# A change to a kernel

A Trainium2 kernel in Tile for eight cores. Each change is traced through the code before it is run; then its result is given, and at the end why.

## The inputs

From the reference program:

~~~python
kernel_name = 'mk_hybrid_d1_jaxref_r8_0e3858'
~~~

The reference program's inputs, by name, type and shape, before any split over the cores:

~~~text
L0_attn_a_hidden_states: bfloat16 [4, 1024, 128]
L0_attn_a_Wq: bfloat16 [128, 128]
L0_attn_a_bq: bfloat16 [128]
L0_attn_a_Wk: bfloat16 [128, 128]
L0_attn_a_bk: bfloat16 [128]
L0_attn_a_Wv: bfloat16 [128, 128]
L0_attn_a_bv: bfloat16 [128]
L0_attn_a_Wo: bfloat16 [128, 128]
L0_attn_a_bo: bfloat16 [128]
L0_attn_b_Wq: bfloat16 [128, 128]
L0_attn_b_bq: bfloat16 [128]
L0_attn_b_Wk: bfloat16 [128, 128]
L0_attn_b_bk: bfloat16 [128]
L0_attn_b_Wv: bfloat16 [128, 128]
L0_attn_b_bv: bfloat16 [128]
L0_attn_b_Wo: bfloat16 [128, 128]
L0_attn_b_bo: bfloat16 [128]
L0_ffn_gate_w: bfloat16 [32, 128]
L0_ffn_gate_bias: bfloat16 [32]
L0_ffn_expert_gate: bfloat16 [32, 64, 128]
L0_ffn_expert_up: bfloat16 [32, 64, 128]
L0_ffn_expert_down: bfloat16 [32, 128, 64]
L0_ffn_shared_gate: bfloat16 [128, 128]
L0_ffn_shared_up: bfloat16 [128, 128]
L0_ffn_shared_down: bfloat16 [128, 128]
~~~

## The kernel

This version passes the check below. Parts that the changes do not touch are left out, as marked.

~~~python
from contextlib import ExitStack
import numpy as np
import ml_dtypes
import concourse.bass as bass
import concourse.tile as tile
from concourse import mybir
from concourse.libnrt import (
    PhysicalAddress,
    get_dma_mask_from_physical,
    logical_to_physical_core_id,
)
from concourse.kernels.custom_comms.operand import DstId, remote_transfer
F32 = mybir.dt.float32
F32R = mybir.dt.float32r
BF16 = mybir.dt.bfloat16
F16 = mybir.dt.float16
I32 = mybir.dt.int32
ACT = mybir.ActivationFunctionType
ALU = mybir.AluOpType
AX = mybir.AxisListType
NC = 8
S, E = 1024, 128
OWN = 512
LH, RH = 25, 9
NK = LH + OWN + RH
QB = 86
NB = 6
SCALE = 8.0 ** -0.5
NEG = -1e30
SAFE = 60.0
def input_shard_spec():
    return {"L0_attn_a_hidden_states": (("core_a", "core_b"), None, None)}
def _block(b):
    nq = min(QB, OWN - QB * b)
    return nq, nq + LH + RH
# ... lines 36 to 48 left out
def _window_table():
    i = (np.arange(2)[:, None, None] * OWN + np.arange(OWN)[None, :, None])
    j = i - LH + np.arange(LH + RH + 1)[None, None, :]
    cs = i // 10 * 10
    ok = ((j >= cs) & (j < np.minimum(cs + 10, S))) | ((j >= i - 25) & (j < cs))
    ok &= (j >= 0) & (j < S)
    return np.where(ok, 0.0, NEG).reshape(2, 8, 64 * (LH + RH + 1)).astype(ml_dtypes.bfloat16)
def _const_f32():
    c = np.zeros((128, 148), np.float32)
    c[:, :128] = np.eye(128)
    for j in range(4):
        c[:, 128 + j] = (np.arange(128) // 8) % 4 == j
    c[:, 132:] = np.arange(128)[:, None] // 8 == np.arange(16)
    return c
def kernel(tc, ins, outs):
# ... lines 64 to 66 left out
    V, A, P, T = nc.vector, nc.scalar, nc.gpsimd, nc.tensor
# ... lines 68 to 73 left out
    with (
        nc.allow_low_precision(reason="fp16/bf16 operands with fp32 accumulation"),
        nc.allow_non_contiguous_dma(reason="small bias loads"),
        tc.tile_pool(name="const", bufs=1) as cp,
        tc.tile_pool(name="work", bufs=2) as wp,
        tc.tile_pool(name="big", bufs=1) as bp,
        tc.tile_pool(name="rot3", bufs=3) as rp,
        tc.tile_pool(name="epool", bufs=5) as ep,
        tc.tile_pool(name="dram", bufs=2, space=bass.MemoryType.DRAM) as dp,
        tc.tile_pool(name="ps_s", bufs=3, space=bass.MemoryType.PSUM) as pss,
        tc.tile_pool(name="ps_m", bufs=1, space=bass.MemoryType.PSUM) as psm,
        tc.tile_pool(name="ps_a", bufs=1, space=bass.MemoryType.PSUM) as psa,
        ExitStack() as ctx,
    ):
        xs = bp.tile([128, OWN], F16, name="xs")
        xr = bp.tile([128, OWN], F16, name="xr")
        gas = [bp.tile([128, 8, 2, E], BF16, name=f"ga{hx}") for hx in range(2)]
        ctx.enter_context(tc.manual_schedule())
        xo = cp.tile([128, 4, E], BF16, name="xo")
# ... lines 93 to 95 left out
        xh = cp.tile([LH + RH, E], BF16, name="xh")
        cf = cp.tile([128, 148], F32, name="cf")
# ... lines 98 to 101 left out
        nhalf = cp.tile([128, 8], F32, name="nhalf")
        V.memset(nhalf[:], -0.5)
        idb = cp.tile([128, 128], BF16, name="idb")
        hblk = cp.tile([128, 16], BF16, name="hblk")
        ones = cp.tile([16, 128], F32, name="ones")
        V.memset(ones[:], 1.0)
        consts = cp.tile([128, 2], F32, name="consts")
# ... lines 109 to 114 left out
        def load_w(eng, k):
            w = cp.tile([g(k).shape[0], 128], BF16, name=k + "_n")
            eng.dma_start(out=w[:], in_=g(k)[:, :])
            wn[k] = w
# ... lines 119 to 121 left out
        mk = cp.tile([128, NB, 128], BF16, name="mk")
# ... lines 123 to 125 left out
        bcol_b = cp.tile([128, 4], BF16, name="bcol_b")
        bcols = ("attn_a_bq", "attn_a_bv", "attn_b_bq", "attn_b_bk")
        nc.sync.dma_start(out=bcol_b[:, 0:1], in_=g(bcols[0])[:].unsqueeze(1))
        brow = cp.tile([128, 3, 128], BF16, name="brow")
        brows = ("attn_a_bo", "attn_b_bo", "attn_b_bv")
        dperm = dp.tile([16, 128, 2, 64], BF16, name="dperm")
# ... lines 132 to 134 left out
        egT = cp.tile([128, 16, 128], BF16, name="egT")
        nc.sync.dma_start_transpose(
            egT[:].rearrange("p e i -> p (e i)"), g("ffn_expert_gate").rearrange("e i h -> (e i) h"))
        euT = cp.tile([128, 16, 128], BF16, name="euT")
        nc.sync.dma_start_transpose(
            euT[:].rearrange("p e i -> p (e i)"), g("ffn_expert_up").rearrange("e i h -> (e i) h"))
        edT = cp.tile([128, 16, 128], BF16, name="edT")
        nc.sync.dma_start_transpose(
            edT[:].rearrange("p e h -> p (e h)"), dperm[:].rearrange("e h s i -> (e h) (s i)"))
        gb_b = cp.tile([128, 32], BF16, name="gb_b")
        def late_loads():
            load_w(nc.gpsimd, small[3])
            nc.gpsimd.dma_start(out=bcol_b[:, 1:2], in_=g(bcols[1])[:].unsqueeze(1))
            nc.gpsimd.dma_start(out=brow[:, 0], in_=g(brows[0])[:].unsqueeze(0).to_broadcast([128, 128]))
            for k in small[4:]:
                load_w(nc.gpsimd, k)
            for i, k in list(enumerate(brows))[1:]:
                nc.gpsimd.dma_start(out=brow[:, i], in_=g(k)[:].unsqueeze(0).to_broadcast([128, 128]))
            nc.gpsimd.dma_start(out=gb_b[:], in_=g("ffn_gate_bias")[:].unsqueeze(0).to_broadcast([128, 32]))
            for i in range(2, 4):
                nc.gpsimd.dma_start(out=bcol_b[:, i:i + 1], in_=g(bcols[i])[:].unsqueeze(1))
        def transpose_w(keys, dts):
            ps = psm.tile([128, 512], F32, name="m")
            pb = ps[:].bitcast(BF16)
            for i, k in enumerate(keys):
                n = g(k).shape[0]
                T.transpose(pb[:, 128 * i:128 * i + n], wn[k][:], idb[:n, :n])
            for i, (k, dt) in enumerate(zip(keys, dts)):
                n = g(k).shape[0]
                w = cp.tile([128, n], dt, name=k)
                V.tensor_copy(w[:], pb[:, 128 * i:128 * i + n])
                wT[k] = w
        def ln_stats(src, n, t):
            st = wp.tile([128, 4, 6], F32, name="ln_st")
            mv = wp.tile([128, 4, 2], F32, name="ln_mv", bufs=4)
            for i in range(t):
                V.bn_stats(st[:n, i], src[:n, i])
            for i in range(t):
                V.bn_aggr(mv[:n, i], st[:n, i])
            rr = wp.tile([128, 4], F32, name="ln_rr", bufs=4)
            P.tensor_scalar(rr[:n, :t], mv[:n, :t, 1], 1e-5, 1.0, ALU.add, ALU.mult)
            P.tensor_tensor(rr[:n, :t], rr[:n, :t], nhalf[:n, :t], ALU.pow)
            return mv, rr
        def ln_apply(dst, src, n, t, mvrr):
            mv, rr = mvrr
            for i in range(t):
                V.tensor_scalar(dst[:n, i], src[:n, i], mv[:n, i, 0:1], rr[:n, i:i + 1],
                                ALU.subtract, ALU.mult)
        def safe_heads(sq_q, sq_k, bank):
# ... lines 184 to 187 left out
            mx = wp.tile([128, 2, 16], F32, name="sh_mx")
# ... lines 189 to 195 left out
            m2 = wp.tile([16, 2], F32, name="sh_m2")
            V.tensor_reduce(m2[:], ps[0:16, 0:256].rearrange("h (a t) -> h a t", a=2), axis=AX.X, op=ALU.max)
            ok = wp.tile([16, 1], F32, name="sh_ok")
            V.tensor_scalar(ok[:], m2[:, 0:1], m2[:, 1:2], SAFE * SAFE, ALU.mult, ALU.is_le)
            yield
            ps = bank()
            T.matmul(ps[:, 0:1], lhsT=ones[:], rhs=ok[:], start=True, stop=True)
            bad = wp.tile([128, 1], I32, name="sh_bad")
            V.tensor_scalar(bad[:], ps[:, 0:1], 15.5, None, ALU.is_lt)
            yield bad
        def when(bad):
            v = P.value_load(bad[0:1, 0:1], min_val=0, max_val=1)
            for arm in tc.Switch({mybir.EngineType.Pool: v}, 2):
                if arm == 1:
                    yield
        def gexp(x):
            P.tensor_tensor(x, consts[:, 0:1].unsqueeze(2).to_broadcast(list(x.shape)), x, ALU.pow)
        def ginv(x):
            P.tensor_tensor(x, x, consts[:, 1:2].to_broadcast(list(x.shape)), ALU.pow)
        def fold(x, n, tmp=None):
            while n > 1:
                h = n // 2
                lo, hi = (x[tuple([slice(None)] * (len(x.shape) - 1) + [sl])] for sl in (slice(0, h), slice(n - h, n)))
                if tmp is not None:
                    d, m = (t[tuple([slice(None)] * (len(x.shape) - 1) + [slice(0, h)])] for t in tmp)
                    P.tensor_tensor(d, lo, hi, ALU.subtract)
                    P.tensor_scalar(m, d, 0.0, None, ALU.is_gt)
                    P.tensor_tensor(lo, lo, m, ALU.mult)
                    P.tensor_scalar(m, d, 0.0, None, ALU.is_le)
                    P.tensor_tensor(hi, hi, m, ALU.mult)
                P.tensor_tensor(lo, lo, hi, ALU.add)
                n -= h
        def strided(a, *dims):
            return bass.AP(a.tensor, a.offset, [a.ap[0], *dims])
        def small_ps():
            return psm.tile([128, 512], F32, name="m")
        def slot_ps():
            return pss.tile([128, 2, 512], F32, name="s")[:, 0]
        def moe_pre(xin, hx, bank=small_ps):
            src = xin[:, 2 * hx:2 * hx + 2]
            st = ln_stats(src, 128, 2)
            yield
            xl = wp.tile([128, 2, E], F32, name="xl_m")
            ln_apply(xl, src, 128, 2, st)
            ps = bank()
            for t in range(2):
                T.transpose(ps[:, 128 * t:128 * t + 128], xl[:, t], ident)
            xT32 = wp.tile([128, 2, 256], F32, name="xT32")[:, 0]
            V.tensor_copy(xT32, ps[:, 0:256])
            xT16 = wp.tile([128, 256], F16, name="xT16")
            A.copy(xT16[:], ps[:, 0:256])
            yield xT16
            pl = bank()
            for t in range(2):
                T.matmul(pl[:, 32 * t:32 * t + 32], lhsT=xT32[:, 128 * t:128 * t + 128], rhs=gw[:],
                         start=True, stop=True, skip_group_check=True)
            th = wp.tile([128, 2, 32], F32, name="th")
            A.activation(th[:].rearrange("p t e -> p (t e)"), pl[:, 0:64], ACT.Tanh, scale=0.5)
            yield
            ch = wp.tile([128, 2, 32], F32, name="ch")
            V.scalar_tensor_tensor(out=ch[:], in0=th[:], scalar=0.5,
                                   in1=gbh[:].unsqueeze(1).to_broadcast([128, 2, 32]), op0=ALU.mult, op1=ALU.add)
            sco = wp.tile([128, 2, 32], F32, name="sco")
            P.tensor_scalar(sco[:], th[:], 0.5, 0.5, ALU.mult, ALU.add)
            mx = wp.tile([128, 2, 4, 8], F32, name="mx")
            for t in range(2):
                for gr in range(4):
                    V.max(mx[:, t, gr], ch[:, t, 8 * gr:8 * gr + 8])
            gs = wp.tile([128, 2, 8], F32, name="gs")
            V.memset(gs[:], -3e38)
            yield
            V.tensor_tensor(gs[:, :, 0:4].unsqueeze(3), mx[:, :, :, 0:1], mx[:, :, :, 1:2], ALU.add)
            gm = wp.tile([128, 2, 8], F32, name="gm")
            for t in range(2):
                V.max(gm[:, t], gs[:, t])
            gsel = wp.tile([128, 2, 4], F32, name="gsel")
            V.tensor_tensor(gsel[:], gs[:, :, 0:4], gm[:, :, 1:2].to_broadcast([128, 2, 4]), ALU.is_ge)
            mkd = wp.tile([128, 2, 32], F32, name="mkd")
            V.tensor_tensor(mkd[:].rearrange("p t (g e) -> p (t g) e", g=4),
                            ch[:].rearrange("p t (g e) -> p (t g) e", g=4),
                            gsel[:].rearrange("p t g -> p (t g)").unsqueeze(2).to_broadcast([128, 8, 8]),
                            ALU.mult)
            m8 = wp.tile([128, 2, 8], F32, name="m8")
            rep = wp.tile([128, 2, 32], F32, name="rep")
# ... lines 280 to 283 left out
            wk = wp.tile([128, 2, 32], F32, name="wk")
            sm = wp.tile([128, 2], F32, name="sm")
            for t in range(2):
                V.scalar_tensor_tensor(out=wk[:, t], in0=rep[:, t], scalar=-1e29, in1=sco[:, t],
                                       op0=ALU.is_lt, op1=ALU.mult, accum_out=sm[:, t:t + 1])
            V.tensor_scalar(sm[:], sm[:], 1e-20, 0.4, ALU.add, ALU.mult)
            V.reciprocal(sm[:], sm[:])
            for t in range(2):
                V.tensor_scalar(wk[:, t], wk[:, t], sm[:, t:t + 1], None, ALU.mult)
            yield
            pw = bank()
            for t in range(2):
                T.transpose(pw[0:32, 128 * t:128 * t + 128], wk[:, t], ident)
            wTs = wp.tile([32, 256], F16, name="wTs")
            V.tensor_copy(wTs[:], pw[0:32, 0:256])
            yield src, xT16, wTs
        def last(gen):
            for r in gen:
                pass
            return r
        def moe_hidden():
            hw = hw_tile()
            return hw[:, 0:17], hw[:, 17:33]
        def hw_tile():
            return wp.tile([128, 33, 256], F16, name="HW")
        def w_dma(wTs, wB):
            wd = dp.tile([32, 256], F16, name="wd")
            nc.sync.dma_start(out=wd[:], in_=wTs[:])
            for h in range(2):
                for s in range(2):
                    (nc.sync, nc.gpsimd)[s].dma_start(
                        out=wB[64 * s:64 * s + 64, 8 * h:8 * h + 8],
                        in_=wd[16 * h:16 * h + 16].rearrange("(e s) t -> s e t", s=2)[s].unsqueeze(0)
                        .to_broadcast([64, 8, 256]))
        def slot_mm(xT16, pp, evac):
            sc = pss.tile([128, 2, 512], F32, name="s")
            n = 2 if pp < 8 else 1
            for kk, (we, ws) in enumerate(((egT, sgT), (euT, suT))):
                for i in range(n):
                    lhsT = we[:, 2 * pp + i] if pp < 8 else ws[:]
                    T.matmul(sc[:, kk, 256 * i:256 * i + 256], lhsT=lhsT, rhs=xT16[:],
                             start=True, stop=True, skip_group_check=True)
            a = wp.tile([128, 512], F16, name="silu", bufs=9)
            A.activation(a[:, 0:256 * n], sc[:, 0, 0:256 * n], ACT.Silu)
            up = sc[:, 1, 0:256 * n]
            if evac:
                ub = wp.tile([128, 512], F16, name="up", bufs=9)
                A.copy(ub[:, 0:256 * n], up)
                up = ub[:, 0:256 * n]
            return a[:, 0:256 * n], up
        def slot_hu(H, pp, au):
            hp = H[:, 2 * pp:2 * pp + au[0].shape[1] // 256].rearrange("p a b -> p (a b)")
            V.tensor_tensor(hp, *au, ALU.mult)
        def moe_mul(eng, H, wB, pp):
            hp = H[:, 2 * pp:2 * pp + 2].rearrange("p a b -> p (a b)")
            eng.tensor_tensor(hp, hp, wB[:, 2 * pp:2 * pp + 2].rearrange("p a b -> p (a b)"), ALU.mult)
        def moe_down(H, acc, prs, last=True):
            for pr in prs:
                for t in range(2):
                    T.matmul(acc[:, 128 * t:128 * t + 128], lhsT=H[:, pr, 128 * t:128 * t + 128],
                             rhs=(edT[:, pr] if pr < 16 else sdT[:]),
                             start=(pr == 16 and t == 0), stop=(last and pr == 15), skip_group_check=True)
        def moe_out(dst, acc, src):
            V.tensor_tensor(dst[:].rearrange("p t e -> p (t e)"), acc[:, 0:256],
                            src.rearrange("p t e -> p (t e)"), ALU.add)
        def step(gen, n=1):
            for _ in range(n):
                r = next(gen, None)
            return r
        xlh = bp.tile([128, 1, E], F32, name="xl_h")
        xl = bp.tile([128, 4, E], F32, name="xl_a")
        st = ln_stats(xo, 128, 4)
        sth = ln_stats(xh[:].unsqueeze(1), LH + RH, 1)
        late_loads()
        V.tensor_copy(idb[:], ident)
        V.tensor_copy(hblk[:], cf[:, 132:148])
        bcol = cp.tile([128, 4], F32, name="bcol")
        bqs = cp.tile([128, 1], F32, name="bqs")
        gbh = cp.tile([128, 32], F32, name="gbh")
# ... lines 363 to 366 left out
        xT = bp.tile([128, NK], F32, name="xT_a")
        pt = pss.tile([128, 2, 512], F32, name="s")
# ... lines 369 to 375 left out
        kT = bp.tile([128, NK], F32R, name="kT_a")
        pk = pss.tile([128, 2, 512], F32, name="s")
# ... lines 378 to 381 left out
        sqk = wp.tile([128, NK], BF16, name="sq_b", bufs=3)
        A.activation(sqk[:], kT[:].bitcast(F32), ACT.Square)
        qm = bp.tile([128, 4, OWN], F32R, name="qm_a")
        pq = pss.tile([128, 2, 512], F32, name="s")
        T.matmul(pq[:, 0], lhsT=wT["attn_a_Wq"][:], rhs=xT[:, LH:LH + OWN], start=True, stop=True)
        q32 = bp.tile([128, 4, E], F32, name="x3")[:].rearrange("p t e -> p (t e)")
# ... lines 388 to 390 left out
        sqq = wp.tile([128, NK], BF16, name="sq_b", bufs=3)
        A.activation(sqq[:, 0:OWN], q32, ACT.Square)
        vb = bp.tile([128, NB, 16, 10], F32R, name="vb_a")
        on = cp.tile([128, NB, 16, 2], F32, name="ones_a")
        vp = bp.tile([128, 8, 4, 160], F16, name="vp")
# ... lines 396 to 398 left out
        pv = pss.tile([128, 2, 512], F32, name="s")
# ... lines 400 to 403 left out
        for b0, b1, i in ((0, 4, 0), (4, 5, 1), (5, 6, 1)):
# ... lines 405 to 408 left out
        oT = bp.tile([128, OWN], F32, name="oT_a")
        pes, os_ = {}, {}
        def keep_warm(ps, n):
            for i in range(n):
                T.matmul(ps[:, i % 2], lhsT=idb[:], rhs=mk[:, 0:4].rearrange("p b k -> p (b k)"),
                         start=True, stop=True, skip_group_check=True)
        def a_qk(b):
            nq, nk = _block(b)
            q0 = QB * b
            pes[b] = wp.tile([128, 4, 4 * QB], F32R, name="pe")
            sc = [pss.tile([128, 2, 512], F32, name="s") for _ in range(2)]
# ... lines 420 to 431 left out
        def a_pv(b, acc=None):
            nq, nk = _block(b)
            if acc is None:
                acc = psa.tile([128, 512], F32, name="a")
            for h in range(16):
                hw = min(16, h + 8)
                T.matmul(acc[:nq, h * 10:hw * 10],
                         lhsT=pes[b][:nk, h // 4, (h % 4) * nq:(h % 4 + 1) * nq],
                         rhs=vb[:nk, b, h:hw, :].rearrange("p h d -> p (h d)"),
                         start=True, stop=True, skip_group_check=True)
            av = acc[:nq, 0:160].rearrange("p (h d) -> p h d", d=10)
            rc = wp.tile([128, 16, 1], F32, name="rc")
            V.reciprocal(rc[:nq], av[:, :, 8:9])
            os_[b] = wp.tile([128, 16, 8], F32, name="o_a")
            V.tensor_tensor(os_[b][:nq], av[:, :, 0:8], rc[:nq].to_broadcast([nq, 16, 8]), ALU.mult)
        def a_tr(b):
            nq, nk = _block(b)
            pt = psm.tile([128, 512], F32, name="m")
            T.transpose(pt[:, 0:nq], os_[b][:nq].rearrange("p h d -> p (h d)"), ident[:nq, :nq])
            V.tensor_scalar(oT[:, QB * b:QB * b + nq], pt[:, 0:nq], bcol[:, 1:2], None, ALU.add)
        def a_exact(bad):
            NW, CK = LH + RH + 1, 64 + LH + RH
            for _ in when(bad):
                qd = dp.tile([128, OWN], F32, name="ax_qd", bufs=1)
                kd = dp.tile([128, NK], F32, name="ax_kd", bufs=1)
                vd = dp.tile([NK, 128], F32, name="ax_vd", bufs=1)
                od = dp.tile([128, OWN], F32, name="ax_od", bufs=1)
# ... lines 459 to 485 left out
                for i0 in (0, 32):
                    def qw(d):
                        return qa[:, 64 * d + i0:64 * d + i0 + 32].unsqueeze(2).to_broadcast([128, 32, NW])
                    def kw(d):
                        return strided(ka[:, CK * d + i0:], (1, 32), (1, NW))
# ... lines 491 to 503 left out
                    ginv(mx)
                    P.tensor_tensor(sc, sc, mx.unsqueeze(2).to_broadcast([128, 32, NW]), ALU.mult)
                    for d in range(8):
                        P.tensor_tensor(tm, sc, strided(va[:, 8 * i0 + d:], (8, 32), (8, NW)), ALU.mult)
                        fold(tm, NW)
                        P.tensor_copy(oa[:, d, i0:i0 + 32].unsqueeze(2), tm[:, :, 0:1])
                for h in range(16):
                    p = slice(8 * h, 8 * h + 8)
                    P.dma_start(out=od[p].rearrange("d (c i) -> c d i", c=8), in_=oa[p])
                P.dma_start(out=oX[:], in_=od[:])
                P.tensor_tensor(oX[:], oX[:], bcol[:, 1:2].to_broadcast([128, OWN]), ALU.add)
        x1 = bp.tile([128, 4, E], F32, name="x1")
        oX = bp.tile([128, OWN], F32, name="x2")
        P.memset(oX[:], 0.0)
        def a_wo(hx):
            c = slice(256 * hx, 256 * hx + 256)
            V.copy_predicated(oT[:, c], bad[:].to_broadcast([128, 256]), oX[:, c])
            ps = psm.tile([128, 512], F32, name="m")
            for t in range(2):
                lhsT = oT[:].rearrange("f (h p t) -> f h t p", h=2, t=2)[:, hx, t]
                T.matmul(ps[:, 128 * t:128 * t + 128], lhsT=lhsT, rhs=wT["attn_a_Wo"][:],
                         start=True, stop=True, skip_group_check=True)
            V.tensor_tensor(x1[:, 2 * hx:2 * hx + 2].rearrange("p t e -> p (t e)"), ps[:, 0:256],
                            xb[:, 2 * hx:2 * hx + 2].rearrange("p t e -> p (t e)"), ALU.add)
        a_qk(0)
        transpose_w(small[3:4], [F32])
        a_qk(1)
        sh = safe_heads([sqq[:, 128 * i:128 * i + 128] for i in range(4)],
                        [sqk[:, c:c + 128] for c in (0, 128, 256, 384, NK - 128)], small_ps)
        step(sh)
        a_pv(0)
        step(sh)
        xb = bp.tile([128, 4, E], F32, name="xb")
        P.tensor_tensor(xb[:], xo[:], brow[:, 0:1].to_broadcast([128, 4, 128]), ALU.add)
        for b in range(2, NB):
            a_qk(b)
            if b == 2:
                V.tensor_copy(bcol[:, 1:4], bcol_b[:, 1:4])
                V.tensor_scalar(bqs[:], bcol[:, 2:3], SCALE, None, ALU.mult)
                V.tensor_scalar(gbh[:], gb_b[:], 0.5, None, ALU.add)
            a_tr(b - 2)
            if b == 5:
                keep_warm(pss.tile([128, 2, 512], F32, name="s"), 4)
                xT0 = step(p0)
            a_pv(b - 1)
            if b == 3:
                transpose_w(small[4:], [F32] + [BF16] * 6 + [F32])
                sgT, suT, sdT, gw = (wT["ffn_" + k] for k in ("shared_gate", "shared_up", "shared_down", "gate_w"))
            if b == 2:
                bad = step(sh)
                a_exact(bad)
            if b == 4:
                a_wo(0)
                p0 = moe_pre(x1, 0)
                step(p0)
        a_pv(NB - 1, slot_ps())
        a_tr(NB - 2)
        step(p0)
        m0 = {8: slot_mm(xT0, 8, True)}
        a_tr(NB - 1)
        a_wo(1)
        m0[0] = slot_mm(xT0, 0, True)
        cc = ctx.enter_context(tc.collective(
            replica_groups=[list(range(NC))], sems=3, shared_outs=[xr[:], gas[0][:], gas[1][:]]))
        x2 = bp.tile([128, 4, E], F32, name="x2")
        x2b = bp.tile([128, 4, E], F32, name="x2b")
        qb = bp.tile([128, 4, OWN], F32, name="qm_a")[:, 0:2].rearrange("p a b -> p (a b)").bitcast(F16)
        qb = qb.rearrange("p (j t) -> p j t", j=4)
        kb = bp.tile([128, NK], F32, name="kT_a")[:, 0:512].bitcast(F16).rearrange("p (s t) -> p s t", s=2)
        qs16 = bp.tile([128, OWN], F16, name="qs_b")
        def b_v(si, t0, n, ps):
            V.tensor_tensor(
                vp[:, 4 * si + t0:4 * si + t0 + n].rearrange("p t g (j c) -> p t (g j) c", c=40)[:, :, :, 0:8],
                ps.rearrange("p (t h d) -> p t h d", t=n, d=8),
                brow[:, 2].rearrange("p (h d) -> p h d", d=8).unsqueeze(1).to_broadcast([128, n, 16, 8]), ALU.add)
        def b_own(hx):
            c = slice(256 * hx, 256 * hx + 256)
            st = ln_stats(x2[:, 2 * hx:2 * hx + 2], 128, 2)
            P.tensor_tensor(x2b[:, 2 * hx:2 * hx + 2], x2[:, 2 * hx:2 * hx + 2],
                            brow[:, 1:2].to_broadcast([128, 2, 128]), ALU.add)
            yield
            xl = wp.tile([128, 2, E], F32, name="xl_m")
            ln_apply(xl, x2[:, 2 * hx:2 * hx + 2], 128, 2, st)
            ps = psm.tile([128, 512], F32, name="m")
            for t in range(2):
                T.transpose(ps[:, 128 * t:128 * t + 128], xl[:, t], ident)
            V.tensor_copy(xs[:, c], ps[:, 0:256])
            yield
            ps = pss.tile([128, 2, 512], F32, name="s")
            T.matmul(ps[:, 0, 0:256], lhsT=wT["attn_b_Wq"][:], rhs=xs[:, c], start=True, stop=True, skip_group_check=True)
            T.matmul(ps[:, 1, 0:256], lhsT=wT["attn_b_Wk"][:], rhs=xs[:, c], start=True, stop=True, skip_group_check=True)
            for t in range(2):
                T.matmul(ps[:, 0, 256 + 128 * t:384 + 128 * t], lhsT=xs[:, c][:, 128 * t:128 * t + 128],
                         rhs=wT["attn_b_Wv"][:], start=True, stop=True, skip_group_check=True)
            q16 = qs16[:, c]
            A.activation(q16, ps[:, 0, 0:256], ACT.Identity, bias=bqs[:], scale=SCALE)
            A.activation(kb[:, 0, c], ps[:, 1, 0:256], ACT.Identity, bias=bcol[:, 3:4])
            for j in range(4):
                V.tensor_scalar(qb[:, j, c], q16, hms[:, j:j + 1], None, ALU.mult)
            b_v(0, 2 * hx, 2, ps[:, 0, 256:512])
            yield
        def moe_both(p0, p1, xT0, m0, x, dst, after0):
            h0, h1 = moe_hidden(), moe_hidden()
            m1 = {}
            def a0(*pps):
                for pp in pps:
                    if pp not in m0:
                        m0[pp] = slot_mm(xT0, pp, True)
            def b0(*pps):
                for pp in pps:
                    slot_hu(h0[0], pp, m0[pp])
            step(p1)
            step(p0)
            a0(1, 2)
            xT1 = step(p1)
            a0(3)
            step(p0)
            step(p1)
            a0(4)
            w_dma(step(p0)[2], h0[1])
            b0(8)
            step(p1)
            a0(5, 6)
            b0(0, 1)
            step(p1)
            b0(2)
            a0(7)
            m1[8] = slot_mm(xT1, 8, True)
            m1[0] = slot_mm(xT1, 0, True)
            w_dma(step(p1)[2], h1[1])
            b0(3, 4, 5, 6, 7)
            for i in range(8):
                if i > 0:
                    m1[i] = slot_mm(xT1, i, i < 4)
                slot_hu(h1[0], (8, *range(8))[i], m1[(8, *range(8))[i]])
                if i < 4:
                    moe_mul(P, *h0, 2 * i)
                if 2 <= i < 6:
                    moe_mul(V, *h0, 2 * i - 3)
            slot_hu(h1[0], 7, m1[7])
            acc = psa.tile([128, 512], F32, name="a")
            moe_down(h0[0], acc, (16, *range(16)))
            for i in range(2):
                moe_mul(P, *h1, i)
                moe_mul(V, *h1, i + 2)
            moe_out(dst[0], acc, x[:, 0:2])
            acc = slot_ps()
            moe_down(h1[0], acc, (16, 4, 5, 6, 7), last=False)
            step(after0)
            for i in range(4, 8):
                moe_mul(V, *h1, i)
            moe_down(h1[0], acc, (8, 9, 10, 11), last=False)
            step(after0)
            moe_down(h1[0], acc, (0, 1, 2, 3, 12, 13, 14, 15))
            moe_out(dst[1], acc, x[:, 2:4])
        o0, o1 = b_own(0), b_own(1)
        moe_both(p0, moe_pre(x1, 1), xT0, m0, x1, (x2[:, 0:2], x2[:, 2:4]), o0)
        step(o1)
        step(o0)
        def send():
            for arm in tc.SwitchCoreId([mybir.EngineType.Pool], n=256):
                dst = logical_to_physical_core_id(arm.logical ^ 1, arm.node_id_4, trn_type="TRN2")
                pa = PhysicalAddress.from_phys(dst)
                mask = get_dma_mask_from_physical(arm.pa.phys, dst)
                cc.remote_dma_fused([remote_transfer(
                    dst_ids=[DstId(rid=pa.rid, pnc=pa.pnc)], dma_engine_mask=mask,
                    remote_sem=cc.sems[0].sem, src=xs[:], dst=xr[:])])
                cc.wait_inc(cc.sems[0], bin(mask).count("1"), acquire=[xr[:]])
        def kv_partner():
            ps = pss.tile([128, 2, 512], F32, name="s")
            T.matmul(ps[:, 0], lhsT=wT["attn_b_Wk"][:], rhs=xr[:], start=True, stop=True)
            for t in range(4):
                T.matmul(ps[:, 1, 128 * t:128 * t + 128], lhsT=xr[:, 128 * t:128 * t + 128],
                         rhs=wT["attn_b_Wv"][:], start=True, stop=True, skip_group_check=True)
            A.activation(kb[:, 1], ps[:, 0], ACT.Identity, bias=bcol[:, 3:4])
            b_v(1, 0, 4, ps[:, 1])
        units = [(qh, kt) for qh in range(2) for kt in range(8)]
        NU = len(units)
        es, ss, dns, pns, oaccs = {}, {}, {}, {}, {}
        x3 = bp.tile([128, 4, E], F32, name="x3")
        def b_scores(qh, kt, p):
            si, t = kt // 4, kt % 4
            sc = [pss.tile([128, 2, 512], F32, name="s") for _ in range(2)]
            for jx in range(2):
                for gg in range(4):
                    T.matmul(sc[gg // 2][:, gg % 2, 256 * jx:256 * jx + 256],
                             lhsT=kb[32 * gg:32 * gg + 32, si, 128 * t:128 * t + 128],
                             rhs=qb[32 * gg:32 * gg + 32, 2 * p + jx, 256 * qh:256 * qh + 256],
                             start=True, stop=True, skip_group_check=True)
            return sc
        def b_pv(acc, pn, kt):
            for j in range(4):
                for gg in range(4):
                    T.matmul(acc[32 * gg:32 * gg + 32, 0:256],
                             lhsT=vp[:, kt, gg, 32 * j:32 * j + 32], rhs=pn[:, j // 2, gg // 2, gg % 2, j % 2],
                             start=(kt == 0 and j == 0), stop=(kt == 7 and j == 3), skip_group_check=True)
        def b_exact(bad):
            for _ in when(bad):
                qd = dp.tile([128, OWN], F16, name="bx_qd", bufs=1)
                kd = dp.tile([32, 128, 32], F16, name="bx_kd", bufs=1)
                vd = dp.tile([S, 128], F16, name="bx_vd", bufs=1)
                od = dp.tile([128, OWN], F32, name="bx_od", bufs=1)
                P.dma_start(out=qd[:], in_=qs16[:])
                for si in range(2):
                    P.dma_start(out=kd[16 * si:16 * si + 16].rearrange("c f j -> f c j"),
                                in_=kb[:, si].rearrange("f (c j) -> f c j", j=32))
                for t in range(8):
                    P.dma_start(out=vd[128 * t:128 * t + 128].rearrange("k (h d) -> k h d", d=8),
                                in_=vp[:, t].rearrange("k g (j c) -> k (g j) c", c=40)[:, :, 0:8])
                qt = wp.tile([128, 4, 128], F16, name="silu", bufs=9)
                o = bp.tile([128, 4, E], F32, name="xb")
# ... lines 715 to 721 left out
                sc = wp.tile([128, 4, 4 * QB], F32R, name="pe")[:].rearrange("p a b -> p (a b)").bitcast(F32)[:, 0:1024]
# ... lines 723 to 730 left out
                for c in range(32):
# ... lines 732 to 735 left out
                    for t0 in (0, 2):
# ... lines 737 to 749 left out
                        P.tensor_copy(tm2, tm[:, :, 0:1])
                        P.tensor_tensor(tm, sc, tm2.to_broadcast([128, 2, 16, 32]), ALU.mult)
                        P.tensor_copy(sj.rearrange("p t j h -> p t h j"), tm)
                        for t in range(2):
                            for j in range(0, 32, 8):
                                P.tensor_tensor(
                                    p_jf[:, j:j + 8].rearrange("p j (h d) -> p (j h) d", d=8),
                                    vc[:, 128 * j:128 * j + 1024].rearrange("p (x d) -> p x d", d=8),
                                    sj[:, t, j:j + 8].rearrange("p j h -> p (j h)").unsqueeze(2)
                                    .to_broadcast([128, 128, 8]), ALU.mult)
                            fold(p_jf.rearrange("p j f -> p f j"), 32)
                            P.tensor_tensor(o[:, t0 + t], o[:, t0 + t], p_jf[:, 0], ALU.add)
                for f in range(0, 128, 16):
                    for t in range(4):
# ... lines 764 to 766 left out
        def qk(m):
            qh, kt = units[m // 2]
            p = m % 2
            if p == 0:
                es[m // 2] = ep.tile([128, 2, 2, 2, 2, 256], BF16, name="e")
            sc = b_scores(qh, kt, p)
            for gp in range(2):
                A.activation(es[m // 2][:, p, gp].rearrange("p i j q -> p i (j q)"), sc[gp][:], ACT.Exp)
        def den(m):
            n, p = m // 2, m % 2
            if p == 0:
                dns[n] = dbank[:, 256 * (n % 2):256 * (n % 2) + 256]
            for i in range(8):
                gp, gi, jx = i // 4, i // 2 % 2, i % 2
                T.matmul(dns[n], lhsT=idb[:], rhs=es[n][:, p, gp, gi, jx],
                         start=(p == 0 and i == 0), stop=(p == 1 and i == 7))
            if p == 1:
                rcp = rp.tile([128, 256], BF16, name="rcp")
                dsb = rp.tile([128, 256], F32, name="dsb")
                V.tensor_copy(dsb[:], dns[n])
                V.reciprocal(rcp[:], dsb[:])
                pns[n] = es[n][:].bitcast(F16)
                for u in range(4):
                    dst = pns[n][:, u // 2, u % 2].rearrange("p i j q -> p (i j) q")
                    src = es[n][:, u // 2, u % 2].rearrange("p i j q -> p (i j) q")
                    share = {2: ((V, 0, 2), (P, 2, 4)), 3: ((P, 0, 4),)}
                    share = {SWITCH_UNIT: {}, NU - 1: {3: ((V, 0, 2), (P, 2, 4))}}.get(n, share)
                    for eng, lo, hi in share.get(u, ((V, 0, 4),)):
                        eng.tensor_tensor(dst[:, lo:hi], src[:, lo:hi],
                                          rcp[:].unsqueeze(1).to_broadcast([128, hi - lo, 256]), ALU.mult)
        def pv(n):
            qh, kt = units[n]
            if kt == 0:
                oaccs[qh] = psa.tile([128, 512], F32, name="a")
            b_pv(oaccs[qh], pns[n], kt)
            if kt == 7:
                obs[qh] = wp.tile([128, 256], F32, name="ob")
                V.tensor_copy(obs[qh][:], oaccs[qh][:, 0:256])
        obs = {}
        def pick(qh):
            V.copy_predicated(obs[qh][:], bad[:].to_broadcast([128, 256]), obX[:, 256 * qh:256 * qh + 256])
        def wo(qh):
            ps = slot_ps()
            for t in range(2):
                T.matmul(ps[:, 128 * t:128 * t + 128], lhsT=obs[qh][:, 128 * t:128 * t + 128],
                         rhs=wT["attn_b_Wo"][:], start=True, stop=True, skip_group_check=True)
            V.tensor_tensor(x3[:, 2 * qh:2 * qh + 2].rearrange("p t e -> p (t e)"), ps[:, 0:256],
                            x2b[:, 2 * qh:2 * qh + 2].rearrange("p t e -> p (t e)"), ALU.add)
        SWITCH_UNIT = 8
        sqs = []
        def square(eng, src):
            sq = wp.tile([128, NK], BF16, name="sq_b", bufs=3)
            if eng is A:
                A.activation(sq[:, 0:OWN], src, ACT.Square)
            else:
                eng.tensor_tensor(sq[:, 0:OWN], src, src, ALU.mult)
            sqs.append([sq[:, 128 * i:128 * i + 128] for i in range(4)])
        obX = bp.tile([128, OWN], F32, name="oT_a")
        qk(0)
        step(o1)
        dbank = psm.tile([128, 512], F32, name="m")
        for m in range(2 * NU):
            if m == 0:
                step(o1)
                send()
                square(P, qs16[:])
                square(P, kb[:, 0])
            if m == 7:
                kv_partner()
            if m + 1 < 2 * NU:
                qk(m + 1)
            if m % 2 == 1 and m >= 7:
                pv(m // 2 - 3)
            if m >= 1:
                den(m - 1)
            if m == 7:
                P.memset(obX[:], 0.0)
            if m == 8:
                square(A, kb[:, 1])
            if m == 11:
                sh = safe_heads(sqs[0], sqs[1] + sqs[2], slot_ps)
            if m in (11, 13, 15):
                bad = step(sh)
            if m == 2 * SWITCH_UNIT + 2:
                b_exact(bad)
            if m == 23:
                pick(0)
            if m == 26:
                wo(0)
                p0 = moe_pre(x3, 0, slot_ps)
            if m == 27:
                step(p0)
            if m == 31:
                xT0 = step(p0)
        den(2 * NU - 1)
        pv(NU - 3)
        m0 = {8: slot_mm(xT0, 8, True)}
        step(p0)
        m0[0] = slot_mm(xT0, 0, True)
        pv(NU - 2)
        m0[1] = slot_mm(xT0, 1, True)
        m0[2] = slot_mm(xT0, 2, True)
        pv(NU - 1)
        pick(1)
        wo(1)
        ov = out.rearrange("b (c h p t) e -> p (b c) h (t e)", c=2, h=2, t=2)
        ys = [bp.tile([128, 2, E], BF16, name=f"y{hx}") for hx in range(2)]
        def gather(hx):
            return cc.remote_dma_broadcast_einops(gas[hx][:], ys[hx][:], remote_sem=cc.sems[1 + hx],
                                                  repeat="R p t e -> S p R t e")
        def store(hx, inc):
            cc.wait_inc(cc.sems[1 + hx], inc, acquire=[gas[hx][:]])
            nc.sync.dma_start(out=ov[:, :, hx], in_=gas[hx][:].rearrange("p r t e -> p r (t e)"))
        def after():
            incs.append(gather(0))
            yield
        incs = []
        moe_both(p0, moe_pre(x3, 1, slot_ps), xT0, m0, x3, ys, after())
        incs.append(gather(1))
        store(0, incs[0])
        store(1, incs[1])
~~~

## The check

Each version is built for the chip and then run in the instruction-level simulator with its race detector on. The run must end, and the outputs must be finite and agree with the reference within bounds. A version can fail by a data race, a semaphore race, a deadlock, NaN or inf, wrong values, a read of memory that it has not written, or a refusal by the build. The simulator fills memory that was never written with NaN and refuses most reads of bytes that still belong to an earlier tile. Tile gives a tile its slot at its first write; tiles of one tag take their slots in the order in which the code first writes them, while other ready work may be reordered; a deadlock over slots is found when the kernel is built.

## Change 1, to the kernel above

~~~diff
--- before.py
+++ after.py
@@ -237,6 +237,7 @@
             yield
             xl = wp.tile([128, 2, E], F32, name="xl_m")
             ln_apply(xl, src, 128, 2, st)
+            yield
             ps = bank()
             for t in range(2):
                 T.transpose(ps[:, 128 * t:128 * t + 128], xl[:, t], ident)
@@ -311,7 +312,7 @@
             nc.sync.dma_start(out=wd[:], in_=wTs[:])
             for h in range(2):
                 for s in range(2):
-                    (nc.sync, nc.gpsimd)[s].dma_start(
+                    nc.sync.dma_start(
                         out=wB[64 * s:64 * s + 64, 8 * h:8 * h + 8],
                         in_=wd[16 * h:16 * h + 16].rearrange("(e s) t -> s e t", s=2)[s].unsqueeze(0)
                         .to_broadcast([64, 8, 256]))
@@ -544,7 +545,7 @@
             a_tr(b - 2)
             if b == 5:
                 keep_warm(pss.tile([128, 2, 512], F32, name="s"), 4)
-                xT0 = step(p0)
+                xT0 = step(p0, 2)
             a_pv(b - 1)
             if b == 3:
                 transpose_w(small[4:], [F32] + [BF16] * 6 + [F32])
@@ -576,7 +577,7 @@
                 vp[:, 4 * si + t0:4 * si + t0 + n].rearrange("p t g (j c) -> p t (g j) c", c=40)[:, :, :, 0:8],
                 ps.rearrange("p (t h d) -> p t h d", t=n, d=8),
                 brow[:, 2].rearrange("p (h d) -> p h d", d=8).unsqueeze(1).to_broadcast([128, n, 16, 8]), ALU.add)
-        def b_own(hx):
+        def b_own(hx, bank):
             c = slice(256 * hx, 256 * hx + 256)
             st = ln_stats(x2[:, 2 * hx:2 * hx + 2], 128, 2)
             P.tensor_tensor(x2b[:, 2 * hx:2 * hx + 2], x2[:, 2 * hx:2 * hx + 2],
@@ -584,7 +585,7 @@
             yield
             xl = wp.tile([128, 2, E], F32, name="xl_m")
             ln_apply(xl, x2[:, 2 * hx:2 * hx + 2], 128, 2, st)
-            ps = psm.tile([128, 512], F32, name="m")
+            ps = bank()
             for t in range(2):
                 T.transpose(ps[:, 128 * t:128 * t + 128], xl[:, t], ident)
             V.tensor_copy(xs[:, c], ps[:, 0:256])
@@ -602,64 +603,75 @@
                 V.tensor_scalar(qb[:, j, c], q16, hms[:, j:j + 1], None, ALU.mult)
             b_v(0, 2 * hx, 2, ps[:, 0, 256:512])
             yield
-        def moe_both(p0, p1, xT0, m0, x, dst, after0):
-            h0, h1 = moe_hidden(), moe_hidden()
-            m1 = {}
+        def moe_both(p0, p1, h0, xT0, m0, x, dst, after0):
+            routed = p0 is None
+            p0 = iter(()) if routed else p0
+            h1 = moe_hidden()
+            m1, done = {}, set()
             def a0(*pps):
                 for pp in pps:
                     if pp not in m0:
                         m0[pp] = slot_mm(xT0, pp, True)
             def b0(*pps):
                 for pp in pps:
-                    slot_hu(h0[0], pp, m0[pp])
+                    if pp not in done:
+                        done.add(pp)
+                        slot_hu(h0[0], pp, m0[pp])
+            def a1(*pps):
+                for pp in pps:
+                    m1[pp] = slot_mm(xT1, pp, pp < 4 or pp == 8)
+            def b1(*pps):
+                for pp in pps:
+                    slot_hu(h1[0], pp, m1[pp])
             step(p1)
             step(p0)
             a0(1, 2)
-            xT1 = step(p1)
+            if routed:
+                b0(8, 0, 1)
+            xT1 = step(p1, 2)
             a0(3)
             step(p0)
             step(p1)
-            a0(4)
-            w_dma(step(p0)[2], h0[1])
+            a0(4, 5)
+            if not routed:
+                w_dma(step(p0)[2], h0[1])
             b0(8)
             step(p1)
-            a0(5, 6)
+            a0(6)
             b0(0, 1)
             step(p1)
             b0(2)
             a0(7)
-            m1[8] = slot_mm(xT1, 8, True)
-            m1[0] = slot_mm(xT1, 0, True)
+            a1(8, 0, 1)
             w_dma(step(p1)[2], h1[1])
+            for i in range(3):
+                moe_mul(P, *h0, i)
             b0(3, 4, 5, 6, 7)
-            for i in range(8):
-                if i > 0:
-                    m1[i] = slot_mm(xT1, i, i < 4)
-                slot_hu(h1[0], (8, *range(8))[i], m1[(8, *range(8))[i]])
-                if i < 4:
-                    moe_mul(P, *h0, 2 * i)
-                if 2 <= i < 6:
-                    moe_mul(V, *h0, 2 * i - 3)
-            slot_hu(h1[0], 7, m1[7])
+            a1(2, 3, 4)
+            for i in range(3, 8):
+                moe_mul(V, *h0, i)
             acc = psa.tile([128, 512], F32, name="a")
             moe_down(h0[0], acc, (16, *range(16)))
-            for i in range(2):
+            b1(8, 0, 1)
+            moe_out(dst[0], acc, x[:, 0:2])
+            step(after0)
+            a1(5)
+            b1(2, 3)
+            a1(6)
+            step(after0)
+            b1(4)
+            a1(7)
+            for i in range(3):
                 moe_mul(P, *h1, i)
-                moe_mul(V, *h1, i + 2)
-            moe_out(dst[0], acc, x[:, 0:2])
-            acc = slot_ps()
-            moe_down(h1[0], acc, (16, 4, 5, 6, 7), last=False)
             step(after0)
-            for i in range(4, 8):
+            b1(5, 6, 7)
+            step(after0)
+            acc = psa.tile([128, 512], F32, name="a")
+            for i in range(3, 8):
                 moe_mul(V, *h1, i)
-            moe_down(h1[0], acc, (8, 9, 10, 11), last=False)
-            step(after0)
-            moe_down(h1[0], acc, (0, 1, 2, 3, 12, 13, 14, 15))
+            moe_down(h1[0], acc, (16, 0, 1, 2, 3, 6, 7, 8, 9, 10, 11, 4, 5, 12, 13, 14, 15))
             moe_out(dst[1], acc, x[:, 2:4])
-        o0, o1 = b_own(0), b_own(1)
-        moe_both(p0, moe_pre(x1, 1), xT0, m0, x1, (x2[:, 0:2], x2[:, 2:4]), o0)
-        step(o1)
-        step(o0)
+        o0, o1 = b_own(0, small_ps), b_own(1, lambda: psa.tile([128, 512], F32, name="a"))
         def send():
             for arm in tc.SwitchCoreId([mybir.EngineType.Pool], n=256):
                 dst = logical_to_physical_core_id(arm.logical ^ 1, arm.node_id_4, trn_type="TRN2")
@@ -679,7 +691,7 @@
             b_v(1, 0, 4, ps[:, 1])
         units = [(qh, kt) for qh in range(2) for kt in range(8)]
         NU = len(units)
-        es, ss, dns, pns, oaccs = {}, {}, {}, {}, {}
+        es, dns, rcps, pns, oaccs = {}, {}, {}, {}, {}
         x3 = bp.tile([128, 4, E], F32, name="x3")
         def b_scores(qh, kt, p):
             si, t = kt // 4, kt % 4
@@ -785,15 +797,18 @@
                 dsb = rp.tile([128, 256], F32, name="dsb")
                 V.tensor_copy(dsb[:], dns[n])
                 V.reciprocal(rcp[:], dsb[:])
-                pns[n] = es[n][:].bitcast(F16)
-                for u in range(4):
-                    dst = pns[n][:, u // 2, u % 2].rearrange("p i j q -> p (i j) q")
-                    src = es[n][:, u // 2, u % 2].rearrange("p i j q -> p (i j) q")
-                    share = {2: ((V, 0, 2), (P, 2, 4)), 3: ((P, 0, 4),)}
-                    share = {SWITCH_UNIT: {}, NU - 1: {3: ((V, 0, 2), (P, 2, 4))}}.get(n, share)
-                    for eng, lo, hi in share.get(u, ((V, 0, 4),)):
-                        eng.tensor_tensor(dst[:, lo:hi], src[:, lo:hi],
-                                          rcp[:].unsqueeze(1).to_broadcast([128, hi - lo, 256]), ALU.mult)
+                rcps[n] = rcp
+        def norm(n):
+            pns[n] = es[n][:].bitcast(F16)
+            rcp = rcps[n]
+            for u in range(4):
+                dst = pns[n][:, u // 2, u % 2].rearrange("p i j q -> p (i j) q")
+                src = es[n][:, u // 2, u % 2].rearrange("p i j q -> p (i j) q")
+                share = {2: ((V, 0, 2), (P, 2, 4)), 3: ((P, 0, 4),)}
+                share = {SWITCH_UNIT: {}, NU - 1: {3: ((P, 0, 4),)}}.get(n, share)
+                for eng, lo, hi in share.get(u, ((V, 0, 4),)):
+                    eng.tensor_tensor(dst[:, lo:hi], src[:, lo:hi],
+                                      rcp[:].unsqueeze(1).to_broadcast([128, hi - lo, 256]), ALU.mult)
         def pv(n):
             qh, kt = units[n]
             if kt == 0:
@@ -821,24 +836,34 @@
             else:
                 eng.tensor_tensor(sq[:, 0:OWN], src, src, ALU.mult)
             sqs.append([sq[:, 128 * i:128 * i + 128] for i in range(4)])
+        def after1():
+            for _ in range(3):
+                step(o0)
+                yield
+            qk(0)
+            yield
+        moe_both(p0, moe_pre(x1, 1), moe_hidden(), xT0, m0, x1, (x2[:, 0:2], x2[:, 2:4]), after1())
         obX = bp.tile([128, OWN], F32, name="oT_a")
-        qk(0)
-        step(o1)
         dbank = psm.tile([128, 512], F32, name="m")
         for m in range(2 * NU):
             if m == 0:
                 step(o1)
-                send()
-                square(P, qs16[:])
-                square(P, kb[:, 0])
             if m == 7:
                 kv_partner()
             if m + 1 < 2 * NU:
                 qk(m + 1)
+            if m in (1, 2):
+                step(o1)
+            if m == 2:
+                send()
+                square(P, qs16[:])
+                square(P, kb[:, 0])
             if m % 2 == 1 and m >= 7:
                 pv(m // 2 - 3)
             if m >= 1:
                 den(m - 1)
+                if m % 2 == 0 and m < 30:
+                    norm(m // 2 - 1)
             if m == 7:
                 P.memset(obX[:], 0.0)
             if m == 8:
@@ -849,26 +874,39 @@
                 bad = step(sh)
             if m == 2 * SWITCH_UNIT + 2:
                 b_exact(bad)
-            if m == 23:
+            if m == 22:
                 pick(0)
-            if m == 26:
+            if m == 24:
                 wo(0)
-                p0 = moe_pre(x3, 0, slot_ps)
+                p0 = moe_pre(x3, 0, lambda: bank0[0]())
+            if m == 25:
+                step(p0)
             if m == 27:
                 step(p0)
-            if m == 31:
+            if m == 29:
+                bank0 = [slot_ps]
                 xT0 = step(p0)
         den(2 * NU - 1)
+        norm(NU - 2)
+        norm(NU - 1)
+        m0 = {8: slot_mm(xT0, 8, True)}
         pv(NU - 3)
-        m0 = {8: slot_mm(xT0, 8, True)}
         step(p0)
         m0[0] = slot_mm(xT0, 0, True)
+        m0[1] = slot_mm(xT0, 1, True)
         pv(NU - 2)
-        m0[1] = slot_mm(xT0, 1, True)
-        m0[2] = slot_mm(xT0, 2, True)
+        step(p0)
+        for i in (2, 3):
+            m0[i] = slot_mm(xT0, i, True)
         pv(NU - 1)
+        for i in (4, 5):
+            m0[i] = slot_mm(xT0, i, True)
         pick(1)
         wo(1)
+        step(p0)
+        bank0[0] = small_ps
+        hid = moe_hidden()
+        w_dma(step(p0)[2], hid[1])
         ov = out.rearrange("b (c h p t) e -> p (b c) h (t e)", c=2, h=2, t=2)
         ys = [bp.tile([128, 2, E], BF16, name=f"y{hx}") for hx in range(2)]
         def gather(hx):
@@ -881,7 +919,7 @@
             incs.append(gather(0))
             yield
         incs = []
-        moe_both(p0, moe_pre(x3, 1, slot_ps), xT0, m0, x3, ys, after())
+        moe_both(None, moe_pre(x3, 1), hid, xT0, m0, x3, ys, after())
         incs.append(gather(1))
         store(0, incs[0])
         store(1, incs[1])
~~~

### Trace

1. The hunks, in order.
   - `moe_pre`: an extra `yield` after `ln_apply`.
   - `w_dma`: all four loads of `wB` are now on `nc.sync`.
   - Block loop: `xT0 = step(p0, 2)`.
   - `b_own`: takes a `bank`; o1 draws tag `a`, o0 tag `m`.
   - `moe_both`: takes `h0`, gains a `routed` mode, reorders `slot_mm`/`slot_hu`/`moe_mul`/`moe_down`; touches tags `s`, `a`, `silu`, `up`, `HW`.
   - `den` is split into `den` and `norm`, with dict `rcps`.
   - `after1`: new, runs o0 and `qk(0)` inside the first MoE.
   - Main loop: o1, `send`, `square`, `norm`, `pick`, `wo` and p0 move.
   - Tail: more `slot_mm`, `bank0`, `hid`, the routed call.

2. Does each `step` still receive the right yield? `moe_pre` now yields seven times: stats, apply, xT16, tanh, memset, weights, tuple. First MoE, p0: one at b=4, two at b=5 (third is xT16), one before the call, then two in `moe_both`, and `step(p0)[2]` is the seventh. p1: one, `step(p1, 2)` gives the third, then 4, 5, 6, and `step(p1)[2]` the seventh. Second p0: m=25, 27, 29 (third, xT16), then three steps in the tail, then the seventh under `w_dma`. All match.

3. `bank0` is read by a lambda, first in the third segment. `bank0 = [slot_ps]` stands just before that step at m=29. The switch to `small_ps` comes after `den(31)`, whose `V.tensor_copy(dsb[:], dns[n])` is the last reader of `dbank`, so tag `m` can be released.

4. `w_dma` on the sync queue: loads and stores are plain copies without cast, legal on HWDGE. The loads read `wd` after its write; the Trainium skill's DMA page says one queue does not order two DMAs, so a semaphore is needed. `wd` is a pool tile, so Tile draws that dependency.

5. `norm` by hand. m=2: `den(1)` sets `rcps[0]`, then `norm(0)`. m=16: `den(15)`, `norm(7)`. m=28: `den(27)`, `norm(13)`. m=30 is excluded by `m < 30`; units 14 and 15 follow `den(31)`. First readers: `pv(0)` at m=7, `pv(12)` at m=31, `pv(13)` to `pv(15)` in the tail after both norms. Every `pns[n]` exists, and the in-place overwrite of `es[n]` follows both den halves. `rcp` has 3 buffers and at most 2 are live. `e` has 5: unit n is first written at m=2n-1, and `pv(n-5)` comes at m=2n-3. For NU-1, unit slice 2 falls to V by the default, so all four slices are still multiplied.

6. o1 now runs at m=0, 1, 2. Who needs its half? `qk(4)`, issued at m=3, is the first `qk` to read `kb[:, 0, 256:384]`; the third segment ran at m=2. `qk(1..3)` use kt 0 and 1, columns 0 to 255, and the first query half, all from o0. `send()` and `square(P, qs16[:])` follow the third segment at m=2, so `xs` and `qs16` are whole. `kv_partner` at m=7 follows the wait on `cc.sems[0]`. `vp` tiles 2 and 3 are first used by `pv(2)` at m=11.

7. o1's bank is tag `a`, one slot. The previous holder is the second `acc`, read by `moe_out(dst[1], ...)`; the next is `oaccs[0]` at m=7. o1's tile is copied to `xs` in its own segment. It closes.

8. `moe_mul` coverage: P does 0..2 and V 3..7 in both halves, eight in all, each after its `slot_hu` (b0(8), b0(0,1), b0(2) precede P's on h0; b1(0,1) and b1(2,3) precede P's on h1). The `moe_down` list (16, 0-3, 6-11, 4, 5, 12-15) has 17 distinct entries, begins with the start flag at 16 and ends with 15.

9. `silu` has nine slots. First MoE: m0 takes nine, m1[8], m1[0], m1[1] reuse those of m0[8], m0[0], m0[1], consumed earlier. m1[2..4] follow `b0(3, 4, 5, 6, 7)`, m1[5..7] too. In the routed call the nine m0 tiles come after the m1 products of the first MoE. `up` takes fewer. The `done` set stops a second product of units 8, 0 and 1.

10. Tag `s`, three slots, in the first MoE. m1[4] to m1[7] are not evacuated, so each keeps its slot until its `b1`. Slots: 4 takes A, 5 B, 6 C; `b1(4)` precedes `a1(7)`, which takes A. Then the third `step(after0)` runs o0's third segment, which asks for `pss.tile` while 5, 6 and 7 hold all three; `b1(5, 6, 7)` is written after it. Is this a cycle?

11. The dependencies: o0's matmuls need slot B; B is released by `slot_hu` of 5 on V, which needs only the silu of 5 and its PSUM half. It needs nothing from o0. o0's own V work (`qb`, `b_v`) needs o0's matmuls. By data alone there is no cycle. If V kept textual order, `qb` would stand before `slot_hu(5)` and the two would wait on each other. Tile's rule is that same-tag first writes stay in order while other ready work may move; `slot_hu(5)` is ready and has no later `s` tile ahead of it, so it may go first. How far `tc.manual_schedule()` restrains this is not printed, so this stays a risk rather than a proven failure.

12. The same place in the routed call: `after()` issues only a gather, with no `s` tile, so 5, 6, 7 are consumed normally. `qk(0)` in the first call comes after `b1(5, 6, 7)` and can get its two slots.

13. `HW`, two slots, in the MoE calls: first h0 and h1, then `hid`, then h1; the first pair is consumed by the first `moe_down`s. Use of this tag in `b_exact` is left out.

14. `pick(0)` at m=22 follows `pv(7)` at m=21 and `b_exact` at m=18; `wo(0)` at m=24 and p0's stats at m=25 follow. `incs[0]` is appended at the first `step(after0)`, after `ys[0]` is written.

15. Weighing: yields, slots, readers and coverage close. The riskiest new access is o0's `pss.tile` with all three `s` slots held; the release through `slot_hu` of 5 is independent of it, which closes it under Tile's reordering rule. A strict textual order would instead make it a deadlock at build. The forecast is a pass, with deadlock as the main alternative.

Verdict before the run: it passes the check (chance of passing: 60 in 100).

### Result

The version deadlocked.

~~~text
concourse.bass_interp.DeadlockException: Deadlock detected!
Tile s_1403 (needed by I-1404, InstMatmult from kernel.py::594) is waiting for a slot of tag 's' (without tag= or offset=, a tile's tag is its name) of pool 'ps_s' (bufs=3); all of that tag's slots are held by s_1369, s_1378, s_1393.
If the tiles on a line above must be live at the same time, raise bufs= for their tag or give some of them another tag.
Core 0, ins I-1405, InstMatmult from kernel.py::595 deadlocked waiting for instruction I-1404, InstMatmult from kernel.py::594 to start in instruction I-1405
Core 0, ins I-1406, InstMatmult from kernel.py::597 deadlocked waiting for instruction I-1405, InstMatmult from kernel.py::595 to start in instruction I-1406
Core 0, ins I-1406, InstMatmult from kernel.py::597 deadlocked waiting for instruction I-1404, InstMatmult from kernel.py::594 to start in instruction I-1406
Core 0, ins I-1407, InstMatmult from kernel.py::597 deadlocked waiting for instruction I-1406, InstMatmult from kernel.py::597 to start in instruction I-1407
Core 0, ins I-1407, InstMatmult from kernel.py::597 deadlocked waiting for instruction I-1404, InstMatmult from kernel.py::594 to start in instruction I-1407
Core 0, ins I-1407, InstMatmult from kernel.py::597 deadlocked waiting for instruction I-1405, InstMatmult from kernel.py::595 to start in instruction I-1407
Core 0, ins I-1408, InstActivation from kernel.py::600 deadlocked waiting for instruction I-1406, InstMatmult from kernel.py::597 to complete in instruction I-1408
Core 0, ins I-1408, InstActivation from kernel.py::600 deadlocked waiting for instruction I-1407, InstMatmult from kernel.py::597 to complete in instruction I-1408
Core 0, ins I-1408, InstActivation from kernel.py::600 deadlocked waiting for instruction I-1404, InstMatmult from kernel.py::594 to complete in instruction I-1408
Core 0, ins I-1408, InstActivation from kernel.py::600 deadlocked waiting for instruction I-1405, InstMatmult 
~~~

## Trying a fix

Step 10 names it. I-1404 at line 594 is o0's query matmul; s_1369, s_1378, s_1393 are `m1[5]` to `m1[7]`. Step 11's reordering does not occur: `qb` stands before `slot_hu(5)` on V. One product ahead of the segment would free a slot. The printed message is cut.

~~~diff
--- before.py
+++ after.py
@@ -664,6 +664,7 @@
             for i in range(3):
                 moe_mul(P, *h1, i)
+            b1(5)
             step(after0)
-            b1(5, 6, 7)
+            b1(6, 7)
             step(after0)
             acc = psa.tile([128, 512], F32, name="a")
~~~

`b1(5)` needs only the finished silu and up halves of slot 5, so V frees one `s` slot before o0 asks for it. Slots 6 and 7 go before `qk(0)` takes two. No tile is added, and `H` is still multiplied only after its product. The main risk is a later fault that this early stop hid, in the moved o1, `norm` or tail code; tags `a`, `m`, `e` and `silu` close by count. Chance of passing: 82 in 100.

The patched version passed the check.

The run confirms that one multiply before the third segment removes the deadlock, and the check found no second fault behind it; the patched version was not run on a chip. The patch cures the fault. It gives up only placing unit 5's multiply behind o0's third segment on Vector; the rest of the change stays. Evacuating unit 5 in `a1` would, by reading, also free its slot, at the price of a copy.

## Why change 1 failed

The rule that decides the case is Tile's: a slot is released only after its tile's last reader. The code shows that for units 4 to 7 of `m1` this reader is `slot_hu`, since `pp < 4 or pp == 8` leaves them unevacuated. Inside `tc.manual_schedule()` the written order stood on Vector, so a multiply written behind o0's `qb`, which itself waits for the claim, could not serve it.

Before the change, `step(after0)` came only after `slot_hu(h1[0], 7, m1[7])`. The build stops, so no program exists.

The trace in hindsight. Step 10 found the exact place and count. Step 11 went wrong: "`slot_hu(5)` is ready and has no later `s` tile ahead of it, so it may go first". The printed `ctx.enter_context(tc.manual_schedule())`, standing before all of this, was noticed and then set aside as unproven.

The hint lay in the code: with unevacuated tiles, the rest of `moe_both` writes a release before any claim that would need a fourth slot, as `b1(4)` before `a1(7)`.

Step 15's "closes it under Tile's reordering rule" falls with step 11. Step 12's claim about `qk(0)` holds: it follows the multiplies, and in the patched version it still does.

To carry over. When a change moves a step that claims a slot between the claim and the release of other tiles of its tag, count the slots held there in written order; under `tc.manual_schedule()` do not count on a later written release being moved ahead.
